# A change to a kernel

A Trainium2 kernel in Tile for eight cores. Each change is traced through the code before it is run; then its result is given, and at the end why.

## The inputs

From the reference program:

~~~python
kernel_name = 'mk_seq_preln_d1_jaxref_r8_c805de'
~~~

The reference program's inputs, by name, type and shape, before any split over the cores:

~~~text
L0_attn_x: bfloat16 [8, 512, 128]
L0_attn_ln0_g: bfloat16 [128]
L0_attn_ln0_b: bfloat16 [128]
L0_attn_ln1_g: bfloat16 [128]
L0_attn_ln1_b: bfloat16 [128]
L0_attn_time_decay: bfloat16 [128]
L0_attn_time_first: bfloat16 [128]
L0_attn_tm_k: bfloat16 [128]
L0_attn_tm_v: bfloat16 [128]
L0_attn_tm_r: bfloat16 [128]
L0_attn_Wk: bfloat16 [128, 128]
L0_attn_Wv: bfloat16 [128, 128]
L0_attn_Wr: bfloat16 [128, 128]
L0_attn_Wo: bfloat16 [128, 128]
L0_attn_cm_k: bfloat16 [128]
L0_attn_cm_r: bfloat16 [128]
L0_attn_Wck: bfloat16 [128, 512]
L0_attn_Wcv: bfloat16 [512, 128]
L0_attn_Wcr: bfloat16 [128, 128]
L0_ffn_ln1_g: bfloat16 [128]
L0_ffn_ln1_b: bfloat16 [128]
L0_ffn_ln2_g: bfloat16 [128]
L0_ffn_ln2_b: bfloat16 [128]
L0_ffn_Wq: bfloat16 [128, 128]
L0_ffn_Wk: bfloat16 [128, 128]
L0_ffn_Wv: bfloat16 [128, 128]
L0_ffn_Wo: bfloat16 [128, 128]
L0_ffn_Wg: bfloat16 [128, 8]
L0_ffn_W1: bfloat16 [8, 128, 512]
L0_ffn_b1: bfloat16 [8, 512]
L0_ffn_W2: bfloat16 [8, 512, 128]
L0_ffn_b2: bfloat16 [8, 128]
~~~

## The kernel

This version passes the check below.

~~~python
import concourse.bass as bass
import concourse.tile as tile
from concourse import mybir
from concourse.masks import make_identity
from concourse.libnrt import PhysicalAddress, get_dma_mask_from_physical, logical_to_physical_core_id
F32 = mybir.dt.float32
BF = mybir.dt.bfloat16
HF = mybir.dt.float16
ACT = mybir.ActivationFunctionType
ALU = mybir.AluOpType
T, C, FF, E, H = 512, 128, 512, 8, 16
EPS = 1e-5
SHIFT = 40.0
ZLO, ZHI = 1e-25, 1e30
def input_shard_spec():
    return {"L0_attn_x": (("core_a", "core_b", "hbm"), None, None)}
def kernel(tc, ins, outs):
    nc = tc.nc
    V, S, G, P = nc.vector, nc.scalar, nc.gpsimd, nc.tensor
    A = lambda n: ins["L0_attn_" + n]
    Fn = lambda n: ins["L0_ffn_" + n]
    out = outs[0]
    with tc.sbuf_pool(name="w", bufs=1) as wp, tc.sbuf_pool(name="a", bufs=1) as ap:
        def wt(shape, dt=BF, name=None):
            return wp.tile(shape, dt, name=name)
        def at(shape, dt=BF, name=None):
            return ap.tile(shape, dt, name=name)
        xtok = at([128, 4, 128], BF, "xtok")
        names = [("a", "ln0_g"), ("a", "ln0_b"), ("a", "tm_k"), ("a", "tm_v"), ("a", "tm_r"),
                 ("a", "time_decay"), ("a", "time_first")]
        names2 = [("a", "ln1_g"), ("a", "ln1_b"), ("a", "cm_k"), ("a", "cm_r"),
                  ("f", "ln1_g"), ("f", "ln1_b"), ("f", "ln2_g"), ("f", "ln2_b")]
        NV, NV2 = len(names), len(names2)
        vrow = wt([NV, 128], BF, "vrow")
        vrow2 = wt([NV2, 128], BF, "vrow2")
        src = {sn: (A(sn[1]) if sn[0] == "a" else Fn(sn[1])) for sn in names + names2}
        nc.sync.dma_start(out=xtok[:].rearrange("p (f k) c -> p f k c", f=2), in_=A("x")[0].rearrange("(f p k) c -> p f k c", f=2, k=2))
        for i in range(NV):
            nc.sync.dma_start(out=vrow[i:i + 1, :], in_=src[names[i]][:].unsqueeze(0))
        S.preload_act_table_set("natural_log_exp_and_others")
        def load(name, src, shape, eng):
            t = wt(shape, BF, name)
            eng.dma_start(out=t[:], in_=src)
            return t
        wk = load("wk", A("Wk")[:], [128, 128], G)
        ident = wt([128, 128], BF, "ident")
        make_identity(nc, ident[:])
        wr = load("wr", A("Wr")[:], [128, 128], nc.sync)
        wv = load("wv", A("Wv")[:], [128, 128], nc.sync)
        wo = load("wo", A("Wo")[:], [128, 128], G)
        for i in range(NV2):
            (nc.sync if i % 2 else G).dma_start(out=vrow2[i:i + 1, :], in_=src[names2[i]][:].unsqueeze(0))
        wck = load("wck", A("Wck")[:], [128, 512], nc.sync)
        wcr = load("wcr", A("Wcr")[:], [128, 128], G)
        wcv = load("wcv", A("Wcv")[:].rearrange("(c p) d -> p c d", p=128), [128, 4, 128], nc.sync)
        fq = load("fq", Fn("Wq")[:], [128, 128], nc.sync)
        fk = load("fk", Fn("Wk")[:], [128, 128], nc.sync)
        fv = load("fv", Fn("Wv")[:], [128, 128], nc.sync)
        fo = load("fo", Fn("Wo")[:], [128, 128], nc.sync)
        fg = load("fg", Fn("Wg")[:], [128, 8], nc.sync)
        b2 = load("b2", Fn("b2")[:], [8, 128], nc.sync)
        b1r = load("b1r", Fn("b1")[:].rearrange("e (c p) -> (e c) p", p=128), [32, 128], nc.sync)
        w1 = load("w1", Fn("W1")[:].rearrange("e d f -> d e f"), [128, 8, 512], nc.sync)
        w2 = load("w2", Fn("W2")[:].rearrange("e (c p) d -> p e c d", p=128), [128, 8, 4, 128], nc.sync)
        identh = wt([128, 128], HF, "identh")
        cm = wt([128, 128], BF, "cm")
        jm = wt([128, 128], BF, "jm")
        G.memset(jm[:], 1.0 / 128)
        eps1 = wt([128, 1], F32, "eps1")
        V.memset(eps1[:], EPS)
        eps2 = wt([128, 1], F32, "eps2")
        V.memset(eps2[:], EPS * EPS)
        c30 = wt([128, 1], F32, "c30")
        V.memset(c30[:], 30.0)
        every = at([128, 8, 512], BF, "every")
        vec = wt([128, 8], F32, "vec")
        vec2 = wt([128, 8], F32, "vec2")
        hm = wt([128, 4], F32, "hm")
        b1t = wt([128, 32], F32, "b1t")
        ctxT = at([128, 512], HF, "ctxT")
        xmT = at([128, 512], HF, "xmT")
        qT = at([128, 512], HF, "qT")
        kf = at([128, 512], HF, "kf")
        km = at([128, 4, 512], HF, "km")
        vaug = at([128, 4, 16, 9], HF, "vaug")
        ET = mybir.EngineType
        with tc.psum_pool(name="pm", bufs=8) as pm:
            def ps(shape=(128, 512), dt=F32):
                return pm.tile(list(shape), dt, name="ps")
            man = tc.manual_schedule(engines={ET.Activation, ET.DVE, ET.Pool, ET.PE})
            man.__enter__()
            st0 = at([128, 4, 6], F32, "st0")
            mv0 = at([128, 4, 2], F32, "mv0")
            for n in range(4):
                V.bn_stats(out=st0[:, n, :], in_=xtok[:, n, :])
            for n in range(4):
                V.bn_aggr(out=mv0[:, n, :], in_=st0[:, n, :])
            lr0 = at([128, 2, 4], F32, "lr0")
            r0 = at([128, 2, 4], F32, "r0")
            S.activation(out=lr0[:, 0, :], in_=mv0[:, :, 1], func=ACT.Ln, bias=eps2[:], scale=1.0 + EPS)
            S.activation(out=lr0[:, 1, :], in_=mv0[:, :, 1], func=ACT.Ln, bias=eps1[:], scale=1.0)
            S.activation(out=r0[:], in_=lr0[:], func=ACT.Exp, scale=-0.5)
            V.tensor_copy(out=identh[:], in_=ident[:])
            col = {sn: vec[:, i:i + 1] for i, sn in enumerate(names)}
            col.update({sn: vec2[:, i:i + 1] for i, sn in enumerate(names2)})
            xbt = at([128, 4, 128], HF, "xbt")
            for n in range(4):
                V.tensor_scalar(out=xbt[:, n, :], in0=xtok[:, n, :], scalar1=mv0[:, n, 0:1],
                                scalar2=r0[:, 0, n:n + 1], op0=ALU.subtract, op1=ALU.mult)
            pv = ps((128, 8), BF)
            P.transpose(pv[:, :NV], vrow[:], ident[:NV, :NV])
            V.tensor_copy(out=vec[:, :NV], in_=pv[:, :NV])
            dw = wt([128, 1], F32, "dw")
            S.activation(out=dw[:], in_=col[("a", "time_decay")], func=ACT.Exp)
            V.tensor_scalar(out=dw[:], in0=dw[:], scalar1=-1.0, scalar2=None, op0=ALU.mult)
            def mixw(w, t, n, tag, eng, eng2=None):
                wa = wt([128, n], HF, "wa" + tag)
                wb = wt([128, n], HF, "wb" + tag)
                if eng is S:
                    S.activation(out=wa[:], in_=w[:], func=ACT.Copy, scale=t)
                else:
                    eng.tensor_scalar(out=wa[:], in0=w[:], scalar1=t, scalar2=None, op0=ALU.mult)
                (eng2 or eng).tensor_tensor(out=wb[:], in0=w[:], in1=wa[:], op=ALU.subtract)
                return wa, wb
            wka, wkb = mixw(wk, col[("a", "tm_k")], 128, "k", V)
            wra, wrb = mixw(wr, col[("a", "tm_r")], 128, "r", S, G)
            wva, wvb = mixw(wv, col[("a", "tm_v")], 128, "v", S, G)
            xlt = at([128, 4, 128], HF, "xlt")
            xa = at([128, 514], HF, "xa")
            G.memset(xa[:, 0:2], 0.0)
            for f in range(2):
                px = ps((128, 2, 128), HF)
                for k in range(2):
                    n = 2 * f + k
                    P.transpose(px[:, k, :], xbt[:, n, :], identh[:])
                V.tensor_scalar(out=xa[:, 2 + 256 * f:258 + 256 * f].rearrange("c (p k) -> c k p", k=2), in0=px[:],
                                scalar1=col[("a", "ln0_g")], scalar2=col[("a", "ln0_b")], op0=ALU.mult, op1=ALU.add)
            pv2 = ps((128, 8), BF)
            P.transpose(pv2[:], vrow2[:], ident[:NV2, :NV2])
            V.tensor_copy(out=vec2[:], in_=pv2[:])
            def hv(t, f, o=0):
                return t[:, o + 256 * f:o + 256 * f + 256]
            def mix2(wa, wb, x, f, pt):
                P.matmul(pt, lhsT=wa, rhs=hv(x, f, 2), start=True, stop=False)
                P.matmul(pt, lhsT=wb, rhs=hv(x, f, 1), start=False, stop=True)
            pp = at([128, 512], F32, "pp")
            ar = at([128, 4, 512], HF, "ar")
            gg = at([128, 512], F32, "gg")
            G.memset(ar[:, 0, 0:1], 0.0)
            G.memset(gg[:, 0:1], 0.0)
            ku = at([128, 512], F32, "ku")
            e1 = at([128, 512], F32, "e1")
            e2 = at([128, 512], HF, "e2")
            ff = at([128, 2, 512], HF, "ff")
            vb = at([128, 512], HF, "vb")
            sr = at([128, 512], F32, "sr")
            srh = at([128, 512], HF, "srh")
            ab = at([128, 2, 514], HF, "ab")
            G.memset(ab[:, :, 0:2], 0.0)
            ev = at([128, 512], HF, "ev")
            fv2 = at([128, 512], HF, "fv2")
            den = at([128, 512], HF, "den")
            ld = at([128, 512], F32, "ld")
            rd = at([128, 512], HF, "rd")
            num = at([128, 512], HF, "num")
            rwkv = at([128, 512], HF, "rwkv")
            kp, vp, rp = [None] * 2, [None] * 2, [None] * 2
            HH = range(2)
            for f in HH:
                for lst, a_, b_ in ((kp, wka, wkb), (rp, wra, wrb), (vp, wva, wvb)):
                    lst[f] = ps((128, 256))
                    mix2(a_[:], b_[:], xa, f, lst[f][:])
            FS = [slice(0, 256), slice(256, 512)]
            LO, HI = (1, 256), (256, 512)
            def d_scan(f):
                V.tensor_tensor_scan(out=hv(pp, f), data0=dw[:].broadcast_to([128, 256]), data1=kp[f][:],
                                     initial=-1e38 if f == 0 else pp[:, 255:256], op0=ALU.add, op1=ALU.max)
            def d_ar(f):
                lo, hi = LO[f], HI[f]
                V.scalar_tensor_tensor(out=ar[:, 0, lo:hi], in0=pp[:, lo - 1:hi - 1], scalar=dw[:], in1=pp[:, lo:hi],
                                       op0=ALU.add, op1=ALU.subtract)
                V.tensor_tensor(out=hv(ar[:, 1, :], f), in0=kp[f][:], in1=hv(pp, f), op=ALU.subtract)
            def a_ku(f):
                S.activation(out=hv(ku, f), in_=kp[f][:], func=ACT.Identity, bias=col[("a", "time_first")])
            def p_gg(f):
                lo, hi = LO[f], HI[f]
                G.tensor_tensor(out=gg[:, lo:hi], in0=ku[:, lo:hi], in1=pp[:, lo - 1:hi - 1], op=ALU.subtract)
            def a_sig(f):
                S.activation(out=hv(sr, f), in_=rp[f][:], func=ACT.Relu, bias=c30[:])
                S.activation(out=hv(sr, f), in_=hv(sr, f), func=ACT.Exp, scale=-1.0, bias=c30[:])
            def a_sig2(f):
                S.activation(out=hv(sr, f), in_=hv(sr, f), func=ACT.Ln, bias=1.0)
                S.activation(out=hv(srh, f), in_=hv(sr, f), func=ACT.Exp, scale=-1.0)
            def a_e(f):
                S.activation(out=hv(e1, f), in_=hv(ar[:, 0, :], f), func=ACT.Exp)
                S.activation(out=hv(e2, f), in_=hv(ar[:, 1, :], f), func=ACT.Exp)
            def a_vb(f):
                S.activation(out=hv(vb, f), in_=vp[f][:], func=ACT.Copy)
            def d_bb(f):
                V.tensor_tensor_scan(out=hv(ab[:, 1, :], f, 2), data0=hv(e1, f), data1=hv(e2, f),
                                     initial=0.0 if f == 0 else ab[:, 1, 257:258], op0=ALU.mult, op1=ALU.add)
            def d_aa(f):
                V.tensor_tensor(out=hv(ev, f), in0=hv(e2, f), in1=hv(vb, f), op=ALU.mult)
                V.tensor_tensor_scan(out=hv(ab[:, 0, :], f, 2), data0=hv(e1, f), data1=hv(ev, f),
                                     initial=0.0 if f == 0 else ab[:, 0, 257:258], op0=ALU.mult, op1=ALU.add)
            def d_g(f):
                V.tensor_scalar(out=hv(ar[:, 2, :], f), in0=hv(gg, f), scalar1=-1.0, scalar2=0.0, op0=ALU.mult, op1=ALU.min)
                V.tensor_scalar(out=hv(ar[:, 3, :], f), in0=hv(gg, f), scalar1=0.0, scalar2=None, op0=ALU.min)
            def a_ff(f):
                S.activation(out=ff[:, :, FS[f]], in_=ar[:, 2:4, FS[f]], func=ACT.Exp)
            def p_fv(f):
                G.tensor_tensor(out=hv(fv2, f), in0=ff[:, 1, FS[f]], in1=hv(vb, f), op=ALU.mult)
            def d_den(f):
                V.tensor_tensor(out=hv(den, f), in0=ff[:, 0, FS[f]], in1=hv(ab[:, 1, :], f, 1), op=ALU.mult)
                V.tensor_tensor(out=hv(den, f), in0=hv(den, f), in1=ff[:, 1, FS[f]], op=ALU.add)
            def a_rd(f):
                S.activation(out=hv(ld, f), in_=hv(den, f), func=ACT.Ln)
                S.activation(out=hv(rd, f), in_=hv(ld, f), func=ACT.Exp, scale=-1.0)
            def d_num(f):
                V.tensor_tensor(out=hv(num, f), in0=ff[:, 0, FS[f]], in1=hv(ab[:, 0, :], f, 1), op=ALU.mult)
                V.tensor_tensor(out=hv(num, f), in0=hv(num, f), in1=hv(fv2, f), op=ALU.add)
                V.tensor_tensor(out=hv(num, f), in0=hv(num, f), in1=hv(srh, f), op=ALU.mult)
            def d_out(f):
                V.tensor_tensor(out=hv(rwkv, f), in0=hv(num, f), in1=hv(rd, f), op=ALU.mult)
            def p_xlt(n):
                G.tensor_scalar(out=xlt[:, n, :], in0=xtok[:, n, :], scalar1=mv0[:, n, 0:1],
                                scalar2=r0[:, 1, n:n + 1], op0=ALU.subtract, op1=ALU.mult)
            wm = ps((128, 256))
            def warm(rhs, n):
                for _ in range(n):
                    P.matmul(wm[:], lhsT=identh[:], rhs=rhs, start=True, stop=True)
            wom = wt([128, 1], F32, "wom")
            V.tensor_reduce(out=wom[:], in_=wo[:], axis=mybir.AxisListType.X, op=ALU.add)
            V.tensor_scalar(out=wom[:], in0=wom[:], scalar1=-1.0 / 128, scalar2=None, op0=ALU.mult)
            woc = wt([128, 128], HF, "woc")
            V.tensor_scalar(out=woc[:], in0=wo[:], scalar1=wom[:], scalar2=None, op0=ALU.add)
            a_ku(0)
            d_scan(0)
            a_sig(0)
            a_sig2(0)
            d_ar(0)
            warm(hv(ar[:, 1, :], 0), 5)
            a_e(0)
            warm(hv(e2, 0), 5)
            p_gg(0)
            p_xlt(0)
            p_xlt(1)
            d_scan(1)
            a_vb(0)
            a_ku(1)
            d_bb(0)
            d_ar(1)
            a_e(1)
            a_sig(1)
            warm(hv(e2, 1), 6)
            p_gg(1)
            p_xlt(2)
            p_xlt(3)
            d_aa(0)
            d_g(0)
            a_ff(0)
            warm(ff[:, 0, 0:256], 6)
            a_vb(1)
            wcra, wcrb = mixw(wcr, col[("a", "cm_r")], 128, "cr", S, G)
            p_fv(0)
            wcka, wckb = mixw(wck, col[("a", "cm_k")], 512, "ck", S, G)
            d_bb(1)
            d_den(0)
            warm(hv(den, 0), 6)
            a_rd(0)
            d_aa(1)
            d_g(1)
            a_ff(1)
            a_sig2(1)
            warm(ff[:, 0, 256:512], 5)
            d_num(0)
            warm(hv(num, 0), 1)
            p_fv(1)
            sq = at([128, 512], BF, "sq")
            lv = at([128, 512], F32, "lv")
            rs = at([128, 2, 512], F32, "rs")
            xh = at([128, 512], HF, "xh")
            xcm = at([128, 514], HF, "xcm")
            G.memset(xcm[:, 0:2], 0.0)
            s2 = at([128, 512], F32, "s2")
            sg = at([128, 512], HF, "sg")
            kk = at([128, 4, 512], HF, "kk")
            rk = at([128, 512], F32, "rk")
            hT = at([128, 512], HF, "hT")
            G.memset(vaug[:], 1.0)
            def rstd(var, f, i, scale, epst):
                S.activation(out=hv(lv, f), in_=var[:], func=ACT.Ln, bias=epst[:], scale=scale)
                S.activation(out=hv(rs[:, i, :], f), in_=hv(lv, f), func=ACT.Exp, scale=-0.5)
            tv = lambda t, k: t[:].rearrange("c (p k) -> c k p", k=2)[:, k, :]
            x1c, xx1, var1, kv = ([None] * 2 for _ in range(4))
            def lb1(f):
                x1c[f] = ps((128, 256))
                P.matmul(x1c[f][:], lhsT=woc[:], rhs=hv(rwkv, f), start=True, stop=False)
                for k in range(2):
                    P.matmul(tv(x1c[f], k), lhsT=xlt[:, 2 * f + k, :], rhs=identh[:], start=False, stop=(k == 1))
            def lb2a(f):
                S.activation(out=hv(sq, f), in_=x1c[f][:], func=ACT.Square)
            def lb2b(f):
                var1[f] = ps((128, 256))
                P.matmul(var1[f][:], lhsT=jm[:], rhs=hv(sq, f), start=True, stop=True)
            def lb3(f):
                V.tensor_tensor(out=hv(xh, f), in0=x1c[f][:], in1=hv(rs[:, 0, :], f), op=ALU.mult)
                V.tensor_scalar(out=hv(xcm, f, 2), in0=hv(xh, f), scalar1=col[("a", "ln1_g")],
                                scalar2=col[("a", "ln1_b")], op0=ALU.mult, op1=ALU.add)
            d_out(0)
            lb1(0)
            lb2a(0)
            lb2b(0)
            d_den(1)
            warm(hv(den, 1), 5)
            S.activation(out=hv(ld, 1), in_=hv(den, 1), func=ACT.Ln)
            S.activation(out=hv(lv, 0), in_=var1[0][:], func=ACT.Ln, bias=eps1[:], scale=1.0)
            S.activation(out=hv(rd, 1), in_=hv(ld, 1), func=ACT.Exp, scale=-1.0)
            S.activation(out=hv(rs[:, 0, :], 0), in_=hv(lv, 0), func=ACT.Exp, scale=-0.5)
            d_num(1)
            warm(hv(num, 1), 2)
            V.tensor_reduce(out=hm[:], in_=ident[:].rearrange("p (g j d) -> p j g d", g=4, j=4),
                            axis=mybir.AxisListType.XY, op=ALU.add)
            d_out(1)
            lb3(0)
            V.tensor_tensor(out=cm[:], in0=ident[:], in1=jm[:], op=ALU.subtract)
            lb1(1)
            man.__exit__(None, None, None)
            man = tc.manual_schedule(engines={ET.Activation, ET.DVE, ET.PE})
            man.__enter__()
            def xx(f):
                xx1[f] = ps((128, 256))
                P.matmul(xx1[f][:], lhsT=wo[:], rhs=hv(rwkv, f), start=True, stop=False)
                for k in range(2):
                    P.matmul(tv(xx1[f], k), lhsT=xlt[:, 2 * f + k, :], rhs=identh[:], start=False, stop=False)
                    P.matmul(tv(xx1[f], k), lhsT=xtok[:, 2 * f + k, :], rhs=ident[:], start=False, stop=(k == 1))
            pb = ps((128, 32), BF)
            P.transpose(pb[:], b1r[:], ident[:32, :32])
            rrp, kc = [None] * 2, {}
            def rr(f):
                rrp[f] = ps((128, 256))
                mix2(wcra[:], wcrb[:], xcm, f, rrp[f][:])
                kv[f] = ps((128, 256))
            def sgm(f):
                s2f = hv(s2, f)
                S.activation(out=s2f, in_=rrp[f][:], func=ACT.Relu, bias=c30[:])
                yield
                S.activation(out=s2f, in_=s2f, func=ACT.Exp, scale=-1.0, bias=c30[:])
                yield
                S.activation(out=s2f, in_=s2f, func=ACT.Ln, bias=1.0)
                yield
                S.activation(out=hv(sg, f), in_=s2f, func=ACT.Exp, scale=-1.0)
                yield
            def kcm(f, c):
                kc[f, c] = ps((128, 256))
                mix2(wcka[:, c * 128:(c + 1) * 128], wckb[:, c * 128:(c + 1) * 128], xcm, f, kc[f, c][:])
            def rl(f, c):
                kkv = hv(kk[:, c, :], f)
                if c in (0, 3):
                    V.tensor_scalar(out=kkv, in0=kc.pop((f, c))[:], scalar1=0.0, scalar2=None, op0=ALU.max)
                else:
                    S.activation(out=kkv, in_=kc.pop((f, c))[:], func=ACT.Relu)
                V.tensor_tensor(out=kkv, in0=kkv, in1=kkv, op=ALU.mult)
            def kvm(f, c):
                P.matmul(kv[f][:], lhsT=wcv[:, c, :], rhs=hv(kk[:, c, :], f), start=(c == 0), stop=(c == 3))
            def c0(f):
                V.tensor_tensor(out=hv(rk, f), in0=kv[f][:], in1=hv(sg, f), op=ALU.mult)
                V.tensor_tensor(out=hv(xmT, f), in0=hv(rk, f), in1=xx1[f][:], op=ALU.add)
            def c1(f, ps):
                xc2 = ps((128, 256))
                P.matmul(xc2[:], lhsT=cm[:], rhs=hv(xmT, f), start=True, stop=True)
                yield
                S.activation(out=hv(sq, f), in_=xc2[:], func=ACT.Square)
                var = ps((128, 256))
                P.matmul(var[:], lhsT=jm[:], rhs=hv(sq, f), start=True, stop=True)
                yield
                rstd(var, f, 0, 1.0 + EPS, eps2)
                V.tensor_tensor(out=hv(xh, f), in0=xc2[:], in1=hv(rs[:, 0, :], f), op=ALU.mult)
                V.tensor_scalar(out=hv(hT, f), in0=hv(xh, f), scalar1=col[("f", "ln1_g")],
                                scalar2=col[("f", "ln1_b")], op0=ALU.mult, op1=ALU.add)
                yield
            rr(0)
            kcm(0, 0)
            lb2a(1)
            kcm(0, 1)
            g0, g1, q0 = sgm(0), sgm(1), c1(0, ps)
            next(g0)
            lb2b(1)
            rl(0, 0)
            kcm(0, 2)
            kcm(0, 3)
            rl(0, 1)
            rstd(var1[1], 1, 0, 1.0, eps1)
            kvm(0, 0)
            lb3(1)
            next(g0)
            rl(0, 2)
            kvm(0, 1)
            rl(0, 3)
            next(g0)
            xx(0)
            rr(1)
            kcm(1, 0)
            kcm(1, 1)
            kvm(0, 2)
            next(g0)
            kvm(0, 3)
            next(g1)
            rl(1, 0)
            kcm(1, 2)
            kcm(1, 3)
            rl(1, 1)
            c0(0)
            next(g1)
            next(q0)
            rl(1, 2)
            kvm(1, 0)
            kvm(1, 1)
            next(q0)
            next(g1)
            rl(1, 3)
            kvm(1, 2)
            xx(1)
            kvm(1, 3)
            next(g1)
            c0(1)
            next(q0)
            V.tensor_copy(out=b1t[:], in_=pb[:])
            man.__exit__(None, None, None)
        zz = wt([1, 512], BF, "zz")
        G.memset(zz[:], 0.0)
        ones = wt([128, 1], BF, "ones")
        G.memset(ones[:], 1.0)
        I32 = mybir.dt.int32
        def tk(t, f, k):
            return t[:, 256 * f:256 * f + 256].rearrange("c (p k) -> c k p", k=2)[:, k, :]
        rz = at([128, 4, 16], F32, "rz")
        ctok = at([128, 4, 128], HF, "ctok")
        st2 = at([128, 4, 6], F32, "st2")
        mv2 = at([128, 4, 2], F32, "mv2")
        r2 = at([128, 4, 1], F32, "r2")
        ve = at([128, 4, 1], F32, "ve")
        mh = wt([128, 4, 1], F32, "mh")
        G.memset(mh[:], -0.5)
        xh2 = at([128, 4, 128], HF, "xh2")
        mT = at([128, 512], HF, "mT")
        top = at([128, 4, 8], F32, "top")
        ts = at([128, 4], F32, "ts")
        lgs = at([128, 4, 8], F32, "lgs")
        dl = at([128, 4, 8], F32, "dl")
        mk = at([128, 4, 8], F32, "mk")
        gate = at([128, 4, 8], F32, "gate")
        gateb = at([128, 4, 8], HF, "gateb")
        gT = at([8, 4, 128], HF, "gT")
        acc = at([128, 4, 128], F32, "acc")
        yo = at([128, 512], BF, "yo")
        ok = at([128, 2, 32], F32, "ok")
        okc = at([128, 1], F32, "okc")
        okb = at([128, 1], BF, "okb")
        rzi = at([128, 2, 32], F32, "rzi")
        flag = at([1, 1], mybir.dt.int32, "flag")
        hm16 = wt([128, 16], F32, "hm16")
        st1 = at([128, 4, 6], F32, "st1")
        mv1 = at([128, 4, 2], F32, "mv1")
        r1 = at([128, 4, 1], F32, "r1")
        ve1 = at([128, 4, 1], F32, "ve1")
        xl2t = at([128, 4, 128], HF, "xl2t")
        manual = {ET.Activation, ET.PE, ET.DVE, ET.Pool}
        with tc.psum_pool(name="psc", bufs=2) as psc, tc.sbuf_pool(name="et", bufs=6) as ep, \
                tc.sbuf_pool(name="hh", bufs=20) as hp:
            man = tc.manual_schedule(engines=manual)
            man.__enter__()
            def att_s(f, j, gp, kp_):
                sp = psc.tile([128, 2, 512], F32, name="sc")
                for gi in range(2):
                    g = 2 * gp + gi
                    for i in range(2):
                        kt = 2 * kp_ + i
                        P.matmul(sp[:, gi, 256 * i:256 * i + 256],
                                 lhsT=km[32 * g:32 * g + 32, j, kt * 128:(kt + 1) * 128],
                                 rhs=qT[32 * g:32 * g + 32, 256 * f:256 * f + 256], start=True, stop=True,
                                 tile_position=(32 * g, 0))
                et = ep.tile([128, 2, 512], BF, name="et")
                S.activation(out=et[:], in_=sp[:], func=ACT.Exp, scale=8.0 ** -0.5, bias=-SHIFT)
                return et
            def att_v(et, f, j, gp, kp_):
                for gi in range(2):
                    h = 4 * (2 * gp + gi) + j
                    for i in range(2):
                        ev_ = et[:, gi, 256 * i:256 * i + 256].rearrange("p (q k) -> p k q", k=2)
                        kt = 2 * kp_ + i
                        for k in range(2):
                            P.matmul(ctx[f][:, k, h, :], lhsT=ev_[:, k, :], rhs=vaug[:, kt, h, :],
                                     start=False, stop=(kt == 3), skip_group_check=True)
            def post(f, cx, tanh):
                ns = slice(2 * f, 2 * f + 2)
                V.tensor_copy(out=rzi[:, f, :].rearrange("p (a h) -> p a h", a=2), in_=cx[:, :, :, 8])
                V.reciprocal(out=rz[:, ns, :], in_=rzi[:, f, :].rearrange("p (a h) -> p a h", a=2))
                V.tensor_tensor(out=ctok[:, ns, :].rearrange("p a (h d) -> p (a h) d", d=8),
                                in0=cx[:, :, :, 0:8].rearrange("p a h d -> p (a h) d"),
                                in1=rz[:, ns, :].rearrange("p a h -> p (a h)").unsqueeze(2).broadcast_to([128, 32, 8]),
                                op=ALU.mult)
                yield
                pct = ph((128, 256), HF)
                for k in range(2):
                    P.transpose(pct[:, k * 128:(k + 1) * 128], ctok[:, 2 * f + k, :], identh[:])
                V.tensor_copy(out=ctxT[:, 256 * f:256 * f + 256], in_=pct[:])
                yield
                x2 = ph((128, 2, 128))
                for k in range(2):
                    P.matmul(x2[:, k, :], lhsT=identh[:], rhs=xl2t[:, 2 * f + k, :], start=True, stop=False)
                    P.matmul(x2[:, k, :], lhsT=ctxT[:, 256 * f + 128 * k:256 * f + 128 * k + 128], rhs=fo[:],
                             start=False, stop=True)
                for k in range(2):
                    V.bn_stats(out=st2[:, 2 * f + k, :], in_=x2[:, k, :])
                for k in range(2):
                    V.bn_aggr(out=mv2[:, 2 * f + k, :], in_=st2[:, 2 * f + k, :])
                V.tensor_scalar(out=ve[:, ns, :], in0=mv2[:, ns, 1:2], scalar1=EPS, scalar2=None, op0=ALU.add)
                G.tensor_tensor(out=r2[:, ns, :], in0=ve[:, ns, :], in1=mh[:, ns, :], op=ALU.pow)
                for k in range(2):
                    n = 2 * f + k
                    V.tensor_scalar(out=xh2[:, n, :], in0=x2[:, k, :], scalar1=mv2[:, n, 0:1], scalar2=r2[:, n, :],
                                    op0=ALU.subtract, op1=ALU.mult)
                yield
                pm2 = ph((128, 2, 128), HF)
                for k in range(2):
                    n = 2 * f + k
                    P.transpose(pm2[:, k, :], xh2[:, n, :], identh[:])
                V.tensor_scalar(out=mT[:, 256 * f:256 * f + 256], in0=pm2[:].rearrange("c k p -> c (k p)"),
                                scalar1=col[("f", "ln2_g")], scalar2=col[("f", "ln2_b")], op0=ALU.mult, op1=ALU.add)
                yield
                lg = ph((128, 2, 8))
                for k in range(2):
                    n = 2 * f + k
                    P.matmul(lg[:, k, :], lhsT=mT[:, n * 128:n * 128 + 128], rhs=fg[:], start=True, stop=True)
                V.tensor_copy(out=lgs[:, ns, :], in_=lg[:])
                for k in range(2):
                    V.max(out=top[:, 2 * f + k, :], in_=lgs[:, 2 * f + k, :])
                V.tensor_tensor(out=ts[:, ns], in0=top[:, ns, 0], in1=top[:, ns, 1], op=ALU.add)
                V.scalar_tensor_tensor(out=dl[:, ns, :], in0=lgs[:, ns, :], scalar=-2.0,
                                       in1=ts[:, ns].unsqueeze(2).broadcast_to([128, 2, 8]), op0=ALU.mult, op1=ALU.add)
                V.tensor_tensor(out=mk[:, ns, :], in0=lgs[:, ns, :],
                                in1=top[:, ns, 1].unsqueeze(2).broadcast_to([128, 2, 8]), op=ALU.is_ge)
                yield
                if tanh:
                    S.activation(out=dl[:, ns, :], in_=dl[:, ns, :], func=ACT.Tanh, scale=-0.5)
                    V.tensor_scalar(out=dl[:, ns, :], in0=dl[:, ns, :], scalar1=0.5, scalar2=0.5, op0=ALU.mult, op1=ALU.add)
                else:
                    V.tensor_scalar(out=dl[:, ns, :], in0=dl[:, ns, :], scalar1=30.0, scalar2=None, op0=ALU.min)
                    S.activation(out=dl[:, ns, :], in_=dl[:, ns, :], func=ACT.Exp)
                    V.tensor_scalar(out=dl[:, ns, :], in0=dl[:, ns, :], scalar1=1.0, scalar2=None, op0=ALU.add)
                    V.reciprocal(out=dl[:, ns, :], in_=dl[:, ns, :])
                V.tensor_tensor(out=gate[:, ns, :], in0=dl[:, ns, :], in1=mk[:, ns, :], op=ALU.mult)
                V.tensor_copy(out=gateb[:, ns, :], in_=gate[:, ns, :])
                yield
                pg = ph((8, 2, 128), HF)
                for k in range(2):
                    P.transpose(pg[:, k, :], gateb[:, 2 * f + k, :], identh[:])
                V.tensor_copy(out=gT[:, ns, :], in_=pg[:])
                yield
                pr = ph((128, 2, 128))
                for k in range(2):
                    P.matmul(pr[:, k, :], lhsT=identh[:], rhs=xl2t[:, 2 * f + k, :], start=True, stop=False)
                    P.matmul(pr[:, k, :], lhsT=ctxT[:, 256 * f + 128 * k:256 * f + 128 * k + 128], rhs=fo[:],
                             start=False, stop=False)
                    P.matmul(pr[:, k, :], lhsT=tk(xmT, f, k), rhs=identh[:], start=False, stop=False)
                    P.matmul(pr[:, k, :], lhsT=gT[:, 2 * f + k, :], rhs=b2[:], start=False, stop=True)
                V.tensor_copy(out=acc[:, ns, :], in_=pr[:])
            def okz():
                for f in range(2):
                    zv = rzi[:, f, :]
                    V.tensor_scalar(out=ok[:, f, :], in0=zv, scalar1=ZLO, scalar2=None, op0=ALU.is_ge)
                    V.scalar_tensor_tensor(out=ok[:, f, :], in0=zv, scalar=ZHI, in1=ok[:, f, :],
                                           op0=ALU.is_le, op1=ALU.mult)
                V.tensor_reduce(out=okc[:], in_=ok[:].rearrange("p f z -> p (f z)"), axis=mybir.AxisListType.X, op=ALU.add)
                V.tensor_copy(out=okb[:], in_=okc[:])
            def okm(ph):
                pf = ph((128, 32))
                P.matmul(pf[0:1, 0:1], lhsT=okb[:], rhs=ones[:], start=True, stop=True)
                V.tensor_copy(out=flag[:], in_=pf[0:1, 0:1])
            def fallback(ph, pcx, psc, post, h0, h1_, h2_, h3_, early):
                V.tensor_reduce(out=hm16[:], in_=ident[:].rearrange("p (h d) -> p h d", d=8), axis=mybir.AxisListType.X,
                                op=ALU.add)
                ctxF = at([128, 4, 16, 9], F32, "ctxF")
                qm = at([128, 512], HF, "qm")
                nm = at([128, 4], F32, "nm")
                ee = at([128, 512], HF, "ee")
                eT = at([128, 4, 128], HF, "eT")
                with tc.For_i(0, 16, 1) as h:
                    V.tensor_scalar(out=qm[:], in0=qT[:], scalar1=hm16[:, bass.ds(h, 1)], scalar2=None, op0=ALU.mult)
                    for n in range(4):
                        s_ = psc.tile([128, 2, 512], F32, name="sc")
                        P.matmul(s_[:, 0, :], lhsT=tk(qm, n // 2, n % 2), rhs=kf[:], start=True, stop=True)
                        V.tensor_reduce(out=nm[:, n:n + 1], in_=s_[:, 0, :], axis=mybir.AxisListType.X, op=ALU.max)
                        V.tensor_scalar(out=nm[:, n:n + 1], in0=nm[:, n:n + 1], scalar1=-(8.0 ** -0.5), scalar2=None,
                                        op0=ALU.mult)
                        S.activation(out=ee[:], in_=s_[:, 0, :], func=ACT.Exp, scale=8.0 ** -0.5, bias=nm[:, n:n + 1])
                        pT = ph((128, 4, 128), HF)
                        for kt in range(4):
                            P.transpose(pT[:, kt, :], ee[:, kt * 128:kt * 128 + 128], identh[:])
                        V.tensor_copy(out=eT[:], in_=pT[:])
                        cx = pcx.tile([128, 512], F32, name="ctx")
                        for kt in range(4):
                            P.matmul(cx[:, 0:9], lhsT=eT[:, kt, :],
                                     rhs=vaug[:, kt, bass.ds(h, 1), :].rearrange("p a d -> p (a d)"),
                                     start=(kt == 0), stop=(kt == 3))
                        V.tensor_copy(out=ctxF[:, n, bass.ds(h, 1), :].rearrange("p a d -> p (a d)"), in_=cx[:, 0:9])
                for _ in post(0, ctxF[:, 0:2], False):
                    pass
                for _ in post(1, ctxF[:, 2:4], True):
                    pass
                for e, hs, w in ((0, h0, 256), (1, h1_, 256), (2, h2_, 512), (3, h3_, 512)):
                    for c in range(len(hs)):
                        s_ = psc.tile([128, 2, 512], F32, name="sc")
                        P.matmul(s_[:, 0, 0:w], lhsT=w1[:, e, c * 128:(c + 1) * 128], rhs=mT[:, 0:w], start=True, stop=True)
                        S.activation(out=hs[c][:, 0:w], in_=s_[:, 0, 0:w], func=ACT.Gelu_apprx_tanh,
                                     bias=b1t[:, e * 4 + c:e * 4 + c + 1])
                for job in early:
                    job()
            def resid(f):
                ns = slice(2 * f, 2 * f + 2)
                pt = ph((128, 2, 128))
                for k in range(2):
                    P.matmul(pt[:, k, :], lhsT=tk(xmT, f, k), rhs=identh[:], start=True, stop=True)
                for k in range(2):
                    V.bn_stats(out=st1[:, 2 * f + k, :], in_=pt[:, k, :])
                for k in range(2):
                    V.bn_aggr(out=mv1[:, 2 * f + k, :], in_=st1[:, 2 * f + k, :])
                V.tensor_scalar(out=ve1[:, ns, :], in0=mv1[:, ns, 1:2], scalar1=EPS, scalar2=None, op0=ALU.add)
                G.tensor_tensor(out=r1[:, ns, :], in0=ve1[:, ns, :], in1=mh[:, ns, :], op=ALU.pow)
                for k in range(2):
                    n = 2 * f + k
                    V.tensor_scalar(out=xl2t[:, n, :], in0=pt[:, k, :], scalar1=mv1[:, n, 0:1], scalar2=r1[:, n, :],
                                    op0=ALU.subtract, op1=ALU.mult)
            def c2(f, ps):
                kp2, qp = ps((128, 256)), ps((128, 256))
                P.matmul(kp2[:], lhsT=fk[:], rhs=hv(hT, f), start=True, stop=True)
                P.matmul(qp[:], lhsT=fq[:], rhs=hv(hT, f), start=True, stop=True)
                S.activation(out=hv(kf, f), in_=kp2[:], func=ACT.Copy)
                V.tensor_copy(out=hv(qT, f), in_=qp[:])
                for j in range(4):
                    V.tensor_scalar(out=hv(km[:, j, :], f), in0=hv(kf, f), scalar1=hm[:, j:j + 1], scalar2=None,
                                    op0=ALU.mult)
            def c3(f, ps):
                vp2 = ps((128, 2, 128))
                for k in range(2):
                    n = 2 * f + k
                    P.matmul(vp2[:, k, :], lhsT=hT[:, n * 128:(n + 1) * 128], rhs=fv[:], start=True, stop=True)
                V.tensor_copy(out=vaug[:, 2 * f:2 * f + 2, :, 0:8], in_=vp2[:].rearrange("p n (h d) -> p n h d", d=8))
            heads = [(j, gp) for j in range(4) for gp in range(2)]
            steps = ([(0, j, gp, kq) for kq in range(2) for j, gp in heads] +
                     [(1, j, gp, kq) for j, gp in heads for kq in range(2)])
            ets = {}
            with tc.psum_pool(name="pm2", bufs=4) as pm2_:
                def ps2(shape, dt=F32):
                    return pm2_.tile(list(shape), dt, name="ps2")
                c2(0, ps2)
                q1 = c1(1, ps2)
                next(q1)
                next(q1)
                next(q1)
                ets[0] = att_s(*steps[0])
                ets[1] = att_s(*steps[1])
                c3(0, ps2)
                c2(1, ps2)
                ets[2] = att_s(*steps[2])
                c3(1, ps2)
                ets[3] = att_s(*steps[3])
            with tc.psum_pool(name="pcx", bufs=2) as pcx, tc.psum_pool(name="pps", bufs=2) as pps:
                def ph(shape, dt=F32):
                    return pps.tile(list(shape), dt, name="ph")
                ctx = []
                for f in range(2):
                    c = pcx.tile([128, 512], F32, name="ctx")
                    P.matmul(c[:, 0:288], lhsT=zz[:, 0:128], rhs=zz[:, 0:288], start=True, stop=False, skip_group_check=True)
                    ctx.append(c[:, 0:288].rearrange("p (a h d) -> p a h d", a=2, h=16))
                p0 = None
                for i, st_ in enumerate(steps):
                    if i >= 4:
                        ets[i] = att_s(*st_)
                    if i == 4:
                        for z in (0, 1, 2):
                            att_v(ets.pop(z), *steps[z])
                    if i >= 5:
                        att_v(ets.pop(i - 2), *steps[i - 2])
                    if i == 5:
                        resid(0)
                    if i == 9:
                        resid(1)
                    if i == 10:
                        pw = ph((128, 512))
                        def warm2(n):
                            for _ in range(n):
                                P.matmul(pw[:], lhsT=identh[:], rhs=qT[:], start=True, stop=True)
                    if i == 17:
                        p0 = post(0, ctx[0], False)
                        next(p0)
                    if i in (19, 21, 24, 25, 27, 29, 31):
                        next(p0, None)
                def w1_pair(e, c0, lo, w, hts):
                    h1 = psc.tile([128, 2, 512], F32, name="sc")
                    for c in (c0, c0 + 1):
                        P.matmul(h1[:, c - c0, 0:w], lhsT=w1[:, e, c * 128:(c + 1) * 128], rhs=mT[:, lo:lo + w],
                                 start=True, stop=True)
                    for c in (c0, c0 + 1):
                        ht = hp.tile([128, 512], BF, name="ht")
                        S.activation(out=ht[:, 0:w], in_=h1[:, c - c0, 0:w], func=ACT.Gelu_apprx_tanh,
                                     bias=b1t[:, e * 4 + c:e * 4 + c + 1])
                        hts.append(ht)
                def w2_jobs(e, fs, hts, last):
                    jobs = []
                    for f in fs:
                        def job(f=f):
                            yp = pcx.tile([128, 512], F32, name="ctx")[:, 0:256].rearrange("p (n c) -> p n c", n=2)
                            o = 256 * (f - fs[0])
                            for n in range(2):
                                for c in range(4):
                                    P.matmul(yp[:, n, :], lhsT=hts[c][:, o + n * 128:o + n * 128 + 128],
                                             rhs=w2[:, e, c, :], start=(c == 0), stop=(c == 3))
                            for n in range(2):
                                m = 2 * f + n
                                dst = yo[:, m * 128:(m + 1) * 128] if f in last else acc[:, m, :]
                                V.scalar_tensor_tensor(out=dst, in0=yp[:, n, :], scalar=gate[:, m, e:e + 1],
                                                       in1=acc[:, m, :], op0=ALU.mult, op1=ALU.add)
                        jobs.append(job)
                    return jobs
                p1 = post(1, ctx[1], True)
                h0, h1_, h2_, h3_ = [], [], [], []
                warm2(1)
                att_v(ets.pop(30), *steps[30])
                att_v(ets.pop(31), *steps[31])
                w1_pair(0, 0, 0, 256, h0)
                w1_pair(0, 2, 0, 256, h0)
                warm2(1)
                next(p1)
                next(p1)
                warm2(1)
                next(p1)
                w1_pair(1, 0, 0, 256, h1_)
                warm2(3)
                early = w2_jobs(0, [0], h0, [])
                early[0]()
                next(p1)
                w1_pair(1, 2, 0, 256, h1_)
                next(p1)
                warm2(2)
                next(p1)
                w1_pair(2, 0, 0, 512, h2_)
                w1_pair(2, 2, 0, 512, h2_)
                warm2(1)
                next(p1)
                okz()
                warm2(1)
                w1_pair(3, 0, 0, 512, h3_)
                early += w2_jobs(1, [0], h1_, [])
                early[1]()
                next(p1, None)
                okm(ph)
                w1_pair(3, 2, 0, 512, h3_)
                warm2(1)
                man.__exit__(None, None, None)
                rv = nc.values_load(flag[0:1, 0:1], min_val=0, max_val=8192)
                with tc.If(rv < 8192):
                    fallback(ph, pcx, psc, post, h0, h1_, h2_, h3_, early)
                with tc.manual_schedule(engines=manual):
                    jobs = w2_jobs(2, [0, 1], h2_, [])
                    seq = [(e, [0, 1], [0] if e == 7 else []) for e in range(4, 8)] + [(0, [1], []), (1, [1], [1])]
                    jobs += w2_jobs(3, [0, 1], h3_, [])
                    for e, fs, last in seq:
                        hts = []
                        for c in (0, 2):
                            w1_pair(e, c, 256 * fs[0], 256 * len(fs), hts)
                            for jb in jobs[:1 if len(jobs) < 4 else 2]:
                                jb()
                            jobs = jobs[1 if len(jobs) < 4 else 2:]
                        if len(fs) == 1:
                            while len(jobs) > 1:
                                jobs.pop(0)()
                        jobs += w2_jobs(e, fs, hts, last)
                    for jb in jobs:
                        jb()
        with tc.collective(replica_groups=[list(range(8))], shared_outs=[every[:]], sems=2) as cc:
            for f in range(2):
                fs = slice(256 * f, 256 * f + 256)
                ov = out[:].rearrange("r (f p k) c -> f p r (k c)", f=2, k=2)[f]
                for arm in tc.SwitchCoreId([mybir.EngineType.Pool, mybir.EngineType.SP]):
                    rank = arm.logical % 8
                    base = arm.logical - rank
                    phys = [logical_to_physical_core_id(base + r, arm.node_id_4) for r in range(8)]
                    if rank:
                        pa = PhysicalAddress.from_phys(phys[0], node_id=arm.node_id_4)
                        cc.remote_dma(every[:, rank, fs], yo[:, fs], remote_sem=cc.sems[f], pid=pa.pnc,
                                      routing_id=pa.rid,
                                      dma_engine_mask=get_dma_mask_from_physical(phys[rank], phys[0]))
                    else:
                        if f == 0:
                            cc.wait_entry_barrier(synchronizes=[every[:]])
                        n = sum(bin(get_dma_mask_from_physical(p, phys[0])).count("1") for p in phys[1:])
                        cc.wait_inc(cc.sems[f], n, acquire=[every[:, :, fs]])
                        nc.sync.dma_start(out=ov[:, 0, :], in_=yo[:, fs])
                        nc.sync.dma_start(out=ov[:, 1:8, :], in_=every[:, 1:8, fs])
~~~

## The check

Each version is built for the chip and then run in the instruction-level simulator with its race detector on. The run must end, and the outputs must be finite and agree with the reference within bounds. A version can fail by a data race, a semaphore race, a deadlock, NaN or inf, wrong values, a read of memory that it has not written, or a refusal by the build. The simulator fills memory that was never written with NaN and refuses most reads of bytes that still belong to an earlier tile. Tile gives a tile its slot at its first write; tiles of one tag take their slots in the order in which the code first writes them, while other ready work may be reordered; a deadlock over slots is found when the kernel is built. The race detector takes semaphore waits and drains, with what follows from them, as order. Queue order serves between TensorE's matmuls and transposes, except in the row-tile case below; on another engine it does not order a compute instruction's write after an earlier compute instruction's read, whatever the distance. It also counts as data races, when nothing orders them, two engines on one PSUM bank and 32-partition quadrant, reads included; two matmuls from different row tiles of one tiling mode into one bank and quadrant; and two Pool instructions in which different Q7 cores both read or both write the same 16 partitions, the cores being counted from each operand's start partition. A wait on an engine's compute instruction covers its earlier compute instructions. Most reads of SBUF or PSUM bytes last written under another tensor's name are refused, padding included.

## Change 1, to the kernel above

~~~diff
--- before.py
+++ after.py
@@ -310,15 +310,16 @@
             d_out(0)
             lb1(0)
             lb2a(0)
+            warm(hv(num, 0), 4)
             lb2b(0)
             d_den(1)
-            warm(hv(den, 1), 5)
+            warm(hv(den, 1), 6)
             S.activation(out=hv(ld, 1), in_=hv(den, 1), func=ACT.Ln)
             S.activation(out=hv(lv, 0), in_=var1[0][:], func=ACT.Ln, bias=eps1[:], scale=1.0)
             S.activation(out=hv(rd, 1), in_=hv(ld, 1), func=ACT.Exp, scale=-1.0)
             S.activation(out=hv(rs[:, 0, :], 0), in_=hv(lv, 0), func=ACT.Exp, scale=-0.5)
             d_num(1)
-            warm(hv(num, 1), 2)
+            warm(hv(num, 1), 1)
             V.tensor_reduce(out=hm[:], in_=ident[:].rearrange("p (g j d) -> p j g d", g=4, j=4),
                             axis=mybir.AxisListType.XY, op=ALU.add)
             d_out(1)
@@ -354,17 +355,22 @@
             def kcm(f, c):
                 kc[f, c] = ps((128, 256))
                 mix2(wcka[:, c * 128:(c + 1) * 128], wckb[:, c * 128:(c + 1) * 128], xcm, f, kc[f, c][:])
-            def rl(f, c):
+            def rl(f, c, sq_=True):
                 kkv = hv(kk[:, c, :], f)
                 if c in (0, 3):
                     V.tensor_scalar(out=kkv, in0=kc.pop((f, c))[:], scalar1=0.0, scalar2=None, op0=ALU.max)
                 else:
                     S.activation(out=kkv, in_=kc.pop((f, c))[:], func=ACT.Relu)
+                if sq_:
+                    sqr(f, c)
+            def sqr(f, c):
+                kkv = hv(kk[:, c, :], f)
                 V.tensor_tensor(out=kkv, in0=kkv, in1=kkv, op=ALU.mult)
             def kvm(f, c):
                 P.matmul(kv[f][:], lhsT=wcv[:, c, :], rhs=hv(kk[:, c, :], f), start=(c == 0), stop=(c == 3))
+            def c0a(f):
+                V.tensor_tensor(out=hv(rk, f), in0=kv[f][:], in1=hv(sg, f), op=ALU.mult)
             def c0(f):
-                V.tensor_tensor(out=hv(rk, f), in0=kv[f][:], in1=hv(sg, f), op=ALU.mult)
                 V.tensor_tensor(out=hv(xmT, f), in0=hv(rk, f), in1=xx1[f][:], op=ALU.add)
             def c1(f, ps):
                 xc2 = ps((128, 256))
@@ -406,11 +412,14 @@
             next(g0)
             kvm(0, 3)
             next(g1)
-            rl(1, 0)
+            rl(1, 0, False)
             kcm(1, 2)
             kcm(1, 3)
-            rl(1, 1)
+            rl(1, 1, False)
+            c0a(0)
+            sqr(1, 0)
             c0(0)
+            sqr(1, 1)
             next(g1)
             next(q0)
             rl(1, 2)
@@ -423,8 +432,12 @@
             xx(1)
             kvm(1, 3)
             next(g1)
+            c0a(1)
             c0(1)
+            q1 = c1(1, ps)
+            next(q1)
             next(q0)
+            next(q1)
             V.tensor_copy(out=b1t[:], in_=pb[:])
             man.__exit__(None, None, None)
         zz = wt([1, 512], BF, "zz")
@@ -655,16 +668,12 @@
                 def ps2(shape, dt=F32):
                     return pm2_.tile(list(shape), dt, name="ps2")
                 c2(0, ps2)
-                q1 = c1(1, ps2)
-                next(q1)
-                next(q1)
                 next(q1)
                 ets[0] = att_s(*steps[0])
                 ets[1] = att_s(*steps[1])
                 c3(0, ps2)
                 c2(1, ps2)
                 ets[2] = att_s(*steps[2])
-                c3(1, ps2)
                 ets[3] = att_s(*steps[3])
             with tc.psum_pool(name="pcx", bufs=2) as pcx, tc.psum_pool(name="pps", bufs=2) as pps:
                 def ph(shape, dt=F32):
@@ -683,7 +692,9 @@
                             att_v(ets.pop(z), *steps[z])
                     if i >= 5:
                         att_v(ets.pop(i - 2), *steps[i - 2])
-                    if i == 5:
+                    if i == 4:
+                        c3(1, ph)
+                    if i == 6:
                         resid(0)
                     if i == 9:
                         resid(1)
~~~

### Trace

1. The diff, hunk by hunk.
 - Four `warm(hv(num, 0), 4)` matmuls enter between `lb2a(0)` and `lb2b(0)`; the den warm goes 5 to 6, the num-1 warm 2 to 1. Buffers: `wm` (tag `ps`), `num`, `den`, `identh`.
 - `rl` gains `sq_`; `sqr` is split off. `c0` splits into `c0a` (`rk` from `kv`, `sg`) and `c0` (`xmT` from `rk`, `xx1`).
 - For half 1, chunks 0 and 1, the squares move after `c0a(0)` and around `c0(0)`.
 - `q1 = c1(1, ps)` is created inside pool `pm`, and two of its three stages run there.
 - In the `pm2` section one `next(q1)` remains, after `c2(0, ps2)`; `c3(1, ps2)` goes.
 - In the steps loop `c3(1, ph)` is added at i == 4, and `resid(0)` moves from 5 to 6.

2. Warm matmuls. Does an added read of `num` meet a writer? `d_num(0)` finishes the last write of columns 0:256 before `d_out(0)`; `d_num(1)` writes 256:512 only. `num` is HF and so is `identh`. `wm` is [128, 256] F32, its own bank, first written long before and never read, so no other engine touches it. The last use of `wm` is still `warm(hv(num, 1), 1)`. This closes.

3. `sqr` split. `rl(1, 0, False)` has VectorE write `kk[:, 0, 256:512]`, and `rl(1, 1, False)` has ScalarE write `kk[:, 1, 256:512]`. The VectorE order is then c0a(0), sqr(1,0), c0(0), sqr(1,1). Is either chunk used unsquared? The readers `kvm(1, 0)` and `kvm(1, 1)` come after `next(q0)` and `rl(1, 2)`, so both squares precede them in the trace. Calls `rl(0, *)`, `rl(1, 2)` and `rl(1, 3)` keep the default `sq_=True`. `sqr` is defined after `rl` but before the first call. All eight chunks are squared once.

4. `c0a(0)` needs `kv[0]` complete: `kvm(0, 3)` with stop precedes it, and the fourth `next(g0)` has written `sg` for half 0. `c0(0)` needs `xx(0)`, which is earlier. For half 1, `kvm(1, 3)`, `xx(1)` and the fourth `next(g1)` all precede `c0a(1)`. Each `c0a` has exactly one matching `c0`. Slots: `kv[0]` frees at `c0a(0)`, no later than before relative to the PE work that follows. No value changes.

5. Slots of `pm` at the new tail. Before xc2(1) is first written, the live tiles are `pb` (until `b1t`), xc2(0), var(0), and `kv[1]` and `xx1[1]` until `c0a(1)` and `c0(1)`. With xc2(1) and var(1) that makes 7 at most, against `bufs=8`. Is the pool a strict ring, so that `pb` would block? About 19 later first writes follow `pb`, while `pb` is held to the end in the passing kernel too, so slots come from a free set. No shortage inside `pm`.

6. Stages of q1 by hand. Stage 1: `P.matmul(xc2[:], lhsT=cm[:], rhs=hv(xmT, 1))`. Then the third `next(q0)` reads var(0) and xc2(0) and writes `hT` half 0. Stage 2: ScalarE squares xc2(1) into `sq` half 1, and PE writes var(1). The earlier user of `sq` half 1 is `lb2b(1)`, long before. Stage 3, `rstd(var, 1, 0, ...)` followed by `V.tensor_tensor(out=hv(xh, f), in0=xc2[:], ...)`, has not run when `man.__exit__` comes and the body of `with tc.psum_pool(name="pm", bufs=8) as pm` ends. It runs two pools later.

7. So are xc2(1) and var(1) readable after `pm` has closed? PSUM has 8 banks, per the Trainium skill's PSUM page. `pm` held all 8 with one-bank tiles. Next, `psc` takes 2 slots of [128, 2, 512] F32, which is 2 x 2 = 4 banks, and `pm2` takes 4 x 1 = 4. Together they cover 8 of 8, so the banks of xc2(1) and var(1) lie in the new pools whichever slots they got. There is no spare bank in which they could outlive `pm` untouched.

8. Program order after the close: `c2(0, ps2)` first. PE: kp2, qp. ScalarE: `kf` copy of kp2. VectorE: `qT` copy of qp, then four `km` multiplies that read `kf`. Only then stage 3 of q1: ScalarE Ln and Exp on var(1), and VectorE multiplying xc2(1). All of this is under `tc.manual_schedule(engines=manual)` with Activation, PE, DVE and Pool in the set, so the order on each engine is the written one.

9. Suppose the close of `pm` hands its space on only when its tiles are released, a release depending on every accessor of the tile. Then the kp2 matmul, the first write in `pm2`, needs the release of xc2(1) and var(1). Those wait for stage 3: the Ln on ScalarE and the multiply on VectorE. The Ln stands behind the `kf` copy, which waits for kp2. The multiply stands behind the `qT` copy, which waits for qp. The cycle is kp2 → release of var(1) → Ln → `kf` copy → kp2. Nothing can move, and the builder finds such a cycle over slots.

10. Could the cycle be avoided bank by bank? If only overlapping banks are waited on, kp2 and qp use two of the four `pm2` banks, and xc2(1) and var(1) might sit elsewhere. Later writers (`att_s(*steps[0])`) come after stage 3 and could wait normally. The exact slots and whether the handover is per pool or per bank are not printed. If instead releases are cut at the close, kp2 or qp might overwrite the bytes first and the read would be refused. So three outcomes hang on the handover; the cycle follows from releases depending on all accessors.

11. Before the change, did any tile cross a pool's end? q0 finished within `pm`, q1 ran wholly in `ps2`, `b1t` was copied out of `pb`, and `ets` live in `ep`, which stays open. The crossing is new, so the passing kernel lends it no support.

12. `c3(1, ph)` at i == 4: `vaug[:, 2:4]` is needed when kt is 2 or 3. Steps 0 to 7 have kq = 0, kt 0 and 1; step 8 is first with kt 2 and its `att_v` runs at i = 10. The writer at i = 4 is in time. `vp2` is [128, 2, 128] F32, 1 KiB in one `ph` bank, freed by its VectorE copy. `pps` has 2 slots, enough with `resid(0)` at 6. `hT` half 1 comes from stage 3, earlier. `ph` is defined before the loop.

13. `resid(0)` at 6 rather than 5: `xl2t` half 0 is first read in `post(0)` stage 3, reached after i = 17. `mh` is set before. This closes.

14. Weighing. The arithmetic splits, the warms and the moved `c3` all hold. The one serious place is stage 3 of q1, which reads two PSUM tiles of the closed `pm` behind `c2(0, ps2)`, whose tiles need the same space. With fixed order on PE, ScalarE and VectorE, a deadlock over the handover at build is the likeliest first failure; a refused read of replaced bytes comes next. A pass remains possible if the handover is bank-wise and the banks happen to differ.

Verdict before the run: it deadlocks (chance of passing: 27 in 100).

### Result

The version deadlocked.

~~~text
concourse.bass_interp.DeadlockException: Deadlock detected!
Core 0, ins I-529, BassTilePoolBoundary (release boundary of pool pm) from kernel.py::87 deadlocked waiting for instruction I-589, InstActivation from kernel.py::292 to complete in instruction I-529
Core 0, ins I-529, BassTilePoolBoundary (release boundary of pool pm) from kernel.py::87 deadlocked waiting for instruction I-591, InstTensorTensor from kernel.py::384 to complete in instruction I-529
Core 0, ins I-565, BassTilePoolBoundary (alloc boundary of pool psc) from kernel.py::482 deadlocked waiting for instruction I-529, BassTilePoolBoundary (release boundary of pool pm) from kernel.py::87 to complete in instruction I-565
Core 0, ins I-576, BassTilePoolBoundary (alloc boundary of pool pm2) from kernel.py::667 deadlocked waiting for instruction I-529, BassTilePoolBoundary (release boundary of pool pm) from kernel.py::87 to complete in instruction I-576
Core 0, ins I-581, InstMatmult from kernel.py::650 deadlocked waiting for instruction I-576, BassTilePoolBoundary (alloc boundary of pool pm2) from kernel.py::667 to complete in instruction I-581
Core 0, ins I-582, InstMatmult from kernel.py::651 deadlocked waiting for instruction I-576, BassTilePoolBoundary (alloc boundary of pool pm2) from kernel.py::667 to complete in instruction I-582
Core 0, ins I-582, InstMatmult from kernel.py::651 deadlocked waiting for instruction I-581, InstMatmult from kernel.py::650 to start in instruction I-582
Core 0, ins I-583, InstActivation from kernel.py::652 deadlocked waiting for instruction I-581, InstMatmult from kernel.py::650 to complete in instruction I-583
Core 0, ins I-583, InstActivation from kernel.py::652 deadlocked waiting f
~~~

## Trying a fix

Step 9 found it: `pm`'s release, I-529, waits for stage 3 of `q1`, the Ln I-589 and the multiply I-591; I-576 waits for I-529, kp2's matmul I-581 for I-576, the `kf` copy I-583 for I-581. The message is cut there. Stage 3 must run inside `pm`.

~~~diff
--- before.py
+++ after.py
@@ -439,4 +439,5 @@
             next(q0)
             next(q1)
+            next(q1)
             V.tensor_copy(out=b1t[:], in_=pb[:])
             man.__exit__(None, None, None)
@@ -669,5 +670,4 @@
                     return pm2_.tile(list(shape), dt, name="ps2")
                 c2(0, ps2)
-                next(q1)
                 ets[0] = att_s(*steps[0])
                 ets[1] = att_s(*steps[1])
~~~

All readers of xc2(1) and var(1) now stand ahead of `c2(0, ps2)`, so the release of `pm` depends on nothing behind kp2. Stage 3 adds no PSUM tile, and `hT` half 1 is ready before `c2(1, ps2)` and `c3(1, ph)`. The remaining risk is a second fault that the deadlock hid, in the moved `c3` or the split squares; slot counts and read orders there look sound, so a pass is likely. Chance of passing: 90 in 100.

The patched version passed the check.

The run confirms that the cycle is gone and that the check finds no other fault behind it; the patched version was not run on a chip. The patch cures the fault. "Stage 3 must run inside `pm`" is too strong: all three stages on `ps2` tiles, as before the change, also keep `pm` free of late readers. Given up is running `c2(0, ps2)` ahead of stage 3. The warms, split squares and moved `c3` were not tested alone.

## Why change 1 failed

The release of a pool is one instruction that waits for late readers of its tiles, and the allocation of the later PSUM pools `psc` and `pm2` waits for that release; the boundary lines of the message show both. Under a manual schedule the written order on each engine holds as well, so the Ln I-589 stands behind the `kf` copy I-583; this closing link is read from the code, since the printed lines of the message do not reach it. Before the change, `q1` took its tiles from `pm2`, so no reader of a `pm` tile stood behind `c2(0, ps2)`.

On a chip. The build stops while the instructions are being ordered, so no program exists and nothing reaches a chip.

The trace in hindsight. Step 9 decided it.

Step 10's doubt is settled: the handover is per pool.

To carry over. When work on a pool's tiles is moved past the end of that Tile pool under a manual schedule, check that no access to those tiles is queued behind, or depends on, work of a later pool that waits for the release.
